# A change to a kernel

A Trainium2 kernel in raw Bass. Each change is traced through the code before it is run; then its result is given, and at the end why.

## The inputs

The reference program's inputs, by name, type and shape:

~~~text
x: float32 [6250, 128]
src: int32 [106250]
dst: int32 [106250]
edge_attr_20: float32 [106250, 20]
edge_weight: float32 [106250]
L0_gnn_phi_w1: float32 [3, 256, 256]
L0_gnn_phi_b1: float32 [3, 256]
L0_gnn_phi_w2: float32 [3, 256, 128]
L0_gnn_phi_b2: float32 [3, 128]
L0_gnn_psi_w1: float32 [3, 128, 256]
L0_gnn_psi_b1: float32 [3, 256]
L0_gnn_psi_w2: float32 [3, 256, 128]
L0_gnn_psi_b2: float32 [3, 128]
L0_gnn_proj_w: float32 [128, 128]
L0_gnn_proj_b: float32 [128]
L1_gnn_W_in2f: float32 [128, 128]
L1_gnn_W_f1: float32 [20, 128]
L1_gnn_b_f1: float32 [128]
L1_gnn_W_f2: float32 [128, 128]
L1_gnn_b_f2: float32 [128]
L1_gnn_W_o1: float32 [128, 128]
L1_gnn_b_o1: float32 [128]
L1_gnn_W_o2: float32 [128, 128]
L1_gnn_b_o2: float32 [128]
~~~

## The kernel

This version passes the check below. Parts that the changes do not touch are left out, as marked.

~~~python
import numpy as np
import concourse.bass as bass
from concourse import mybir
from contextlib import ExitStack
F32 = mybir.dt.float32
BF16 = mybir.dt.bfloat16
I32 = mybir.dt.int32
ALU = mybir.AluOpType
ACT = mybir.ActivationFunctionType
P = 128
NODES, EDGES, D, H, RBF, LAYERS = 6250, 106250, 128, 256, 20, 3
TILES = 4
GROUP = TILES * P
UNROLL = 4
GROUPS = -(-EDGES // (GROUP * UNROLL)) * UNROLL
AHEAD = 4
TABLE = (GROUPS + AHEAD) * TILES
WIN = 42
WIN3 = 3 * WIN
CHUNK = 512
CHUNKS = -(-NODES // CHUNK)
NPAD = CHUNK * CHUNKS
CT = CHUNK // P
NB = -(-NODES // P)
# ... lines 25 to 28 left out
PER_CHUNK = STEPS // CHUNKS
# ... lines 30 to 39 left out
def build(nc, xT, xN, src, dst, rcut, fT, phi_w1, phi_b1, phi_w2, phi_b2, psi_w1, psi_b1, psi_w2,
          psi_b2, psi_b2_last, proj_w, proj_b, w_in2f, w_f1, b_f1, w_f2, b_f2, w_o1, b_o1, w_o2, b_o2, out):
    ctx = ExitStack()
    with ctx:
# ... lines 44 to 47 left out
        def sem(name):
            return ctx.enter_context(nc.semaphore(name))
# ... lines 50 to 53 left out
        rel_d = nc.dram_tensor("relative_targets", [GROUPS + AHEAD, GROUP], BF16, kind="Internal").ap()
        sorted_d = nc.dram_tensor("sorted_messages", [(SPARE + NB) * GROUP, ROW], F32, kind="Internal").ap()
        w1 = sb("w1", [P, LAYERS, 2 * H])
# ... lines 57 to 59 left out
        b1_bc = sb("b1_bc", [P, LAYERS, H])
# ... lines 61 to 74 left out
        bf2_row = sb("bf2_row", [P, D])
        bf2_3 = sb("bf2_3", [P, D], BF16)
        first_row = sb("first_row", [P, P])
        ones = sb("ones", [P, P])
        ones_b = sb("ones_b", [P, P], BF16)
        ident = sb("ident", [P, P])
# ... lines 81 to 83 left out
        dst_f = sb("dst_f", [P, TABLE])
        base_i = sb("base_i", [1, GROUPS + AHEAD], I32)
        outside = sb("outside", [P, 1])
        outside_i = sb("outside_i", [P, 1], I32)
        far_i = sb("far_i", [P, 3], I32)
        far_f = sb("far_f", [P, 4])
# ... lines 90 to 93 left out
        G = sb("G", [P, UNROLL, TILES * H])
# ... lines 95 to 98 left out
        M = sb("M", [P, 2, TILES * H])
        agg = sb("agg", [P, 3, NPAD])
        inv = sb("inv", [P, NPAD])
        hT = sb("hT", [P, NPAD])
# ... lines 103 to 108 left out
        rstd = sb("rstd", [P, CHUNKS * CT])
        x1 = inv[:, :].rearrange("p (t d) -> p t d", d=D)
        rel_w = inv[:, 0:REL_BLOCKS * P // 2].bitcast(BF16).rearrange("p (b e) -> p b e", e=P)
        node_i = inv[:, 3 * GROUP:3 * GROUP + 1].bitcast(I32)
        m_b = G[:, 0, 0:CHUNK]
        t_b = G[:, 0, CHUNK:2 * CHUNK]
        u_b = G[:, 1, :].rearrange("p (h n) -> p h n", h=2)
        r_b = G[:, 2, 0:CHUNK]
        xres = G[:, 2, CHUNK:2 * CHUNK]
        h_b = G[:, 3, 0:CHUNK]
# ... lines 119 to 126 stand in the diff
        y_b = x_b
        far_B = G[:, 0, 0:H]
        far_A3 = G[:, 1, 0:3 * H // 2].bitcast(BF16).rearrange("p (c f) -> p c f", c=3)
        far_hf3 = G[:, 1, 0:3 * D // 2].bitcast(BF16).rearrange("p (c f) -> p c f", c=3)
        far_hot = G[:, 2, 0:CHUNK]
        far_iota = G[:, 3, 0:CHUNK]
        far_m = M[:, 0, 0:H]
        far_hf = M[:, 0, 0:D]
        zone = agg[:, 1:3, :].rearrange("p a n -> p (a n)")
        taken = [0]
        def part(n, dt=F32):
            at = taken[0]
# ... lines 139 to 172 left out
        PX = ps("PX", [P, 4, 512])
        PO = ps("PO", [P, 2, 512])
        PT = ps("PT", [P, 2, 512])
        tab_bank = [PO, PT]
        s_w = sem("weights_in")
        s_tab = sem("edge_tables_in")
        s_pool0 = sem("pool_constants")
        s_c = sem("vector_constants")
        s_bb = sem("bases_spread")
        s_bf2 = sem("bias_split_step")
        s_os = sem("outside_step")
        s_osum = sem("outside_summed")
        s_far_dst = sem("far_dst_in")
        s_far_idx = sem("far_indices")
# ... lines 187 to 209 left out
        s_zero = sem("agg_zeroed")
        s_z = sem("z_ready")
        s_t = sem("vector_step")
        s_m = sem("mean_ready")
# ... lines 214 to 220 stand in the diff
        s_prc = sem("projection_copied")
# ... lines 222 to 229 stand in the diff
        s_y = sem("y_ready")
        s_var = sem("variances_ready")
# ... lines 232 to 277 left out
        s_o2 = sem("o2_ready")
        s_oy = sem("residual_added")
# ... lines 280 to 286 stand in the diff
            return eng.value_load(outside_i[0:1, 0:1], min_val=0, max_val=P * TABLE) > 0
        chunk = lambda k: bass.ds(k * CHUNK, CHUNK)
        @block.sync
# ... lines 290 to 300 stand in the diff
                (pw[:, :], proj_w), (pb_col[:, :], proj_b),
                (win2f[:, :], w_in2f), (wf1[:, :], w_f1), (wf2[:, :], w_f2),
                (wo1[:, :], w_o1), (wo2[:, :], w_o2), (bf1_col[:, :], b_f1), (bo1_col[:, :], b_o1),
                (bo2_bc[:, :], b_o2.to_broadcast([P, D])),
                (c2_bc[:, :], psi_b2_last.to_broadcast([P, D])),
# ... lines 306 to 309 left out
            assert len(loads) == N_W
            for to, of in loads:
                sp.dma_start(to, of).then_inc(s_w, 16)
            sp.wait_ge(s_pool0, 1)
            sp.dma_start(bf2_row[0:3, :], b_f2.to_broadcast([3, D])).then_inc(s_w, 16)
            def store_tables(n, k):
                for half in range(2):
                    q = (n * CHUNKS + k) * 2 + half
                    r = k * CT + 2 * half
                    sp.wait_ge(s_bev, q + 1)
                    sp.dma_start(B_d[n][bass.ds(r * P, 2 * P), :].rearrange("(t p) f -> p t f", p=P),
                                 Bst[:, half, :, :]).then_inc(s_store[half], 16)
# ... lines 322 to 327 left out
            def stored(eng, n):
                for half in range(2):
                    eng.wait_ge(s_store[half], (n + 1) * CHUNKS * 32)
            def load_window(l, g, u):
# ... lines 332 to 336 left out
                sp.dma_start(A3[:, u, 0:width], table[bass.ds(b * 3, WIN3), :]).then_inc(s_win[u], 16)
            def load_rel(g, u):
                sp.dma_start(rel[:, u, :], rel_d[bass.ds(g, 1), :].to_broadcast([WIN3, GROUP])).then_inc(s_rel[u], 16)
            with nc.allow_non_contiguous_dma(reason="rows of a table"):
                sp.wait_ge(s_relw, 2)
                by_tile = rel_d.rearrange("g (j e) -> (g j) e", e=P)
                full = TABLE - REL_REST
                sp.dma_start(by_tile[0:full, :].rearrange("(b p) e -> p b e", p=P),
                             rel_w[:, 0:full // P, :]).then_inc(s_relst, 16)
                sp.dma_start(by_tile[full:TABLE, :], rel_w[0:REL_REST, full // P, :]).then_inc(s_relst, 16)
                sp.wait_ge(s_relst, 32)
                for c in range(2):
# ... lines 349 to 355 stand in the diff
                        load_window(l, u, u)
                        load_rel(u + 2, (u + 2) % UNROLL)
# ... lines 358 to 361 left out
                    with sp.If(any_outside(sp)):
                        sp.wait_ge(s_acc, (l + 1) * GROUPS)
                        with sp.Fori(1, EDGE_TILES + 1, 1) as t:
                            sp.wait_ge(s_far_idx, l * EDGE_TILES + t)
                            sp.dma_start(far_i[:, 0:1], dst[:, bass.ds(t - 1, 1)]).then_inc(s_far_dst, 16)
# ... lines 367 to 428 left out
        def _(pool):
            pool.memset(bf2_row[:, :], 0.0).then_inc(s_pool0, 1)
            pool.memset(first_row[:, :], 0.0).then_inc(s_pool0, 1)
            pool.memset(ident[:, :], 0.0).then_inc(s_pool0, 1)
            pool.memset(ones[:, :], 1.0).then_inc(s_pool0, 1)
# ... lines 434 to 443 left out
            pool.affine_select(out=below[:, :], in_=below[:, :], compare_op=ALU.is_ge, fill=0.0,
                               base=-1, pattern=[[1, P]], channel_multiplier=-1).then_inc(s_pool0, 1)
            pool.affine_select(out=not_below[:, :], in_=not_below[:, :], compare_op=ALU.is_ge, fill=0.0,
                               base=0, pattern=[[-1, P]], channel_multiplier=1).then_inc(s_pool0, 1)
# ... lines 448 to 462 stand in the diff
                    c = l * GROUPS + i * UNROLL + u
                    if u % 2 == 0:
                        pool.wait_ge(s_idx, l * (GROUPS // 2) + i * 2 + u // 2 + (1 if l < LAYERS else 3))
                    if l < LAYERS and not (isinstance(c, int) and c < UNROLL):
# ... lines 467 to 470 left out
                    for j in range(TILES):
                        at = bass.IndirectOffsetOnAxis(ap=idx[:, u * TILES + j:u * TILES + j + 1], axis=0)
                        if l < LAYERS:
                            pool.indirect_dma_start(
                                out=G[:, u, j * H:(j + 1) * H], out_offset=None, in_=B_d[l][:, :], in_offset=at).then_inc(s_G[u], 16)
# ... lines 476 to 482 stand in the diff
                    pool.wait_ge(s_store[half], (l + 1) * CHUNKS * 32)
                rows_in_out(l, 0)
                with pool.Fori(1, GROUPS // UNROLL, 1) as i:
                    rows_in_out(l, i)
                with pool.If(any_outside(pool)):
                    pool.wait_ge(s_acc, (l + 1) * GROUPS)
                    pool.iota(far_iota, pattern=[[1, CHUNK]], base=0, channel_multiplier=0,
                              allow_small_or_imprecise_dtypes=True).then_inc(s_far_iota, 1)
                    with pool.Fori(0, EDGE_TILES, 1) as t:
                        pool.wait_ge(s_far_idx, l * EDGE_TILES + t + 2)
# ... lines 493 to 514 left out
            def mask_prefixes(k, first=False):
                for n in range(PER_CHUNK):
                    at = k * PER_CHUNK + n
# ... lines 518 to 520 left out
                    pool.tensor_tensor(out=picked[:, n % 2, :, :], in0=one_bucket[:, n % 4, :, :],
                                       in1=prefix[:, n % 2, :].unsqueeze(1).to_broadcast([P, STEP, NB]),
                                       op=ALU.mult).then_inc(s_mul, 1)
                pool.wait_ge(s_hs, 3 * k + 3)
                pool.tensor_tensor(out=H3st[:, :, 2, :], in0=xres_t, in1=H3st[:, :, 1, :],
                                   op=ALU.subtract).then_inc(s_hlo, 1)
# ... lines 527 to 530 left out
            with pool.If(any_outside(pool)):
                pool.wait_ge(s_xres, 32 * CHUNKS)
                with pool.Fori(0, EDGE_TILES, 1) as t:
                    pool.wait_ge(s_far_idx, LAYERS * EDGE_TILES + t + 2)
# ... lines 535 to 541 left out
            with pool.Fori(1, GROUPS // UNROLL, 1) as i:
                rows_in_out(LAYERS, i)
# ... lines 544 to 558 stand in the diff
                act.activation(M[:, u % 2, :], M[:, u % 2, :], ACT.Relu).then_inc(s_M, 1)
            def node_step(l, k, first=False):
# ... lines 561 to 564 left out
                if l == 0:
                    act.wait_ge(s_pr, k + 1)
                    if not first:
                        act.wait_ge(s_h, k)
                    act.activation(xres, PX[:, 1, :], ACT.Copy).then_inc(s_prc, 1)
# ... lines 570 to 589 stand in the diff
                with act.Fori(1, GROUPS // UNROLL, 1) as i:
                    for u in range(UNROLL):
                        edge_step(l, i * UNROLL + u, u)
                node_step(l, 0, first=True)
                with act.Fori(1, CHUNKS, 1) as k:
                    node_step(l, k)
# ... lines 596 to 607 stand in the diff
                for n in range(PER_CHUNK):
                    at = k * PER_CHUNK + n
                    act.wait_ge(s_pre, at + 1)
                    if not (first and n < 2):
                        act.wait_ge(s_mul, at - 1)
                    act.activation(prefix[:, n % 2, :], PX[:, 3, 0:NB], ACT.Copy).then_inc(s_ps, 1)
                    to = act.value_load(zero_list[0:1, bass.ds(at, 1)], min_val=0, max_val=SPARE + NB - 1)
                    act.dma_start(sorted_d[bass.ds(to * GROUP, GROUP), :].rearrange("(t p) w -> p t w", p=P),
                                  zero_rows.unsqueeze(1).to_broadcast([P, TILES, ROW])).then_inc(s_clear, 16)
# ... lines 617 to 671 left out
            act.wait_ge(s_var, 2)
# ... lines 673 to 705 stand in the diff
                pe.wait_ge(s_hot, c + 1)
                if not (isinstance(c, int) and c < 2):
                    pe.wait_ge(s_acc, c - 1)
                for h in range(2):
                    for j in range(TILES):
                        mm = pe.matmul(PO[:, s, h * WIN:(h + 1) * WIN], M[:, s, j * H + h * P:j * H + (h + 1) * P],
                                       hot[:, u4, j, :], start=(j == 0), stop=(j == TILES - 1))
                if l == 0:
                    for j in range(TILES):
                        mm = pe.matmul(PO[:, s, 2 * WIN:3 * WIN], ones_b[:, :],
                                       hot[:, u4, j, :].bitcast(BF16)[:, 1::2],
                                       start=(j == 0), stop=(j == TILES - 1))
                mm.then_inc(s_seg, 1)
            def edge_step(l, i, u, first=False):
# ... lines 720 to 724 left out
                for j in range(TILES):
                    mm = pe.matmul(PX[:, 2 * (u % 2) + j // 2, (j % 2) * H:(j % 2 + 1) * H],
# ... lines 727 to 730 left out
            def edge_sums(l, k):
                for h in range(2):
                    mm = pe.matmul(PX[:, 0, :], w2[:, l, h, :], agg[:, h, chunk(k)], start=h == 0, stop=h == 1)
                mm.then_inc(s_z, 1)
            def node_step(l, k, first=False, last=False):
# ... lines 736 to 739 left out
                for h in range(2):
                    mm = pe.matmul(PX[:, 1 + h, :], v1[:, l, h * P:(h + 1) * P], m_b, start=True, stop=True)
                mm.then_inc(s_u, 1)
# ... lines 743 to 745 left out
                if l == 0:
                    pe.matmul(PX[:, 1, :], pw[:, :], hT[:, chunk(k)], start=True, stop=True).then_inc(s_pr, 1)
                if l < LAYERS - 1 and not first:
                    tables(l + 1, k - 1)
                if l < LAYERS - 1:
                    for h in range(2):
                        mm = pe.matmul(PX[:, 3, :], v2[:, l, h, :], u_b[:, h, :], start=h == 0, stop=h == 1)
                else:
                    if not first:
                        pe.wait_ge(s_y, k)
                    for t in range(CT):
                        for h in range(2):
# ... lines 758 to 768 stand in the diff
                for u in range(UNROLL):
# ... lines 770 to 775 left out
                with pe.If(any_outside(pe)):
                    sums = 3 if l == 0 else 2
                    with pe.Fori(0, EDGE_TILES, 1) as t:
                        with pe.Fori(0, CHUNKS, 1) as k:
                            n = (l * EDGE_TILES + t) * CHUNKS + k
                            pe.wait_ge(s_far_hot, n + 1)
                            for h in range(2):
                                mm = pe.matmul(PX[:, h, :], far_m[:, h * P:(h + 1) * P], far_hot,
                                               start=True, stop=True)
                            if l == 0:
                                mm = pe.matmul(PX[:, 2, :], ones[:, :], far_hot, start=True, stop=True)
                            mm.then_inc(s_far_seg, 1)
# ... lines 788 to 813 left out
            def sort_step(n, s):
                pe.wait_ge(s_ob, n + 1)
                for t in range(STEP):
                    mm = pe.matmul(PX[:, 3, 0:NB], below[:, :], one_bucket[:, s, t, :],
# ... lines 818 to 820 left out
                for t in range(STEP):
                    mm = pe.matmul(PX[:, 3, 0:NB], not_below[:, :], one_bucket[:, s, t, :],
                                   start=False, stop=True, skip_group_check=True)
                mm.then_inc(s_cum, 1)
            with pe.Fori(0, CHUNKS, 1) as k:
                pe.wait_ge(s_x1, k + 1)
                for t in range(CT):
                    mm = pe.transpose(PX[:, 0, t * P:(t + 1) * P], x_b[:, t * D:(t + 1) * D], ident[:, :])
                mm.then_inc(s_x1p, 1)
                for n in range(PER_CHUNK):
                    if n == 2:
                        pe.wait_ge(s_x1T, k + 1)
                        for t in range(CT):
                            mm = pe.matmul(PX[:, 1, t * D:(t + 1) * D], m_b[:, t * P:(t + 1) * P], win2f[:, :],
# ... lines 835 to 837 left out
            def filter_step(i, u):
# ... lines 839 to 849 left out
                for j in range(TILES):
                    mm = pe.matmul(PO[:, u % 2, j * D:(j + 1) * D], hotT[:, u % 2, j * P:(j + 1) * P],
# ... lines 852 to 857 left out
                for j in range(TILES):
                    mm = pe.matmul(PX[:, 2 + u % 2, j * D:(j + 1) * D], sp_b[:, u % 2, j * P:(j + 1) * P],
# ... lines 860 to 870 left out
            def sum_sorted(i, u):
# ... lines 872 to 875 left out
                for j in range(TILES):
                    mm = pe.matmul(PX[:, u % 3, 0:P], sorted_rows[:, u, j, 0:D], hot128[:, u % 2, j, :],
# ... lines 878 to 885 left out
            def out_hidden(k):
                pe.matmul(PX[:, 0, :], wo1[:, :], agg[:, 0, chunk(k)], start=True, stop=True).then_inc(s_o1, 1)
            def out_product(k, first=False):
# ... lines 889 to 891 left out
                for t in range(CT):
                    mm = pe.matmul(PX[:, 3, t * D:(t + 1) * D], sp_b[:, 0, t * P:(t + 1) * P], wo2[:, :],
                                   start=True, stop=True)
                mm.then_inc(s_o2, 1)
# ... lines 896 to 904 left out
                out_product(k)
# ... lines 906 to 917 stand in the diff
                ins.then_inc(s_bf2, 1)
                dve.wait_ge(s_bf2, bf2_steps[0])
# ... lines 920 to 970 stand in the diff
                    dve.tensor_copy(far_i[:, 2:3], src_t[:, bass.ds(t, 1)])
                dve.tensor_scalar(far_i[:, 1:2], far_i[:, 0:1], 0, None, ALU.max)
            def far_edges(l):
                with dve.If(any_outside(dve)):
                    dve.wait_ge(s_acc, (l + 1) * GROUPS)
                    dve.wait_ge(s_far_iota, l + 1)
                    with dve.Fori(0, EDGE_TILES, 1) as t:
# ... lines 978 to 981 left out
                        dve.tensor_scalar(far_f[:, 1:2], dst_f[:, bass.ds(t, 1)], 0.0, None,
                                          ALU.is_lt).then_inc(s_far_step, 1)
                        dve.wait_ge(s_far_step, step + 1)
                        dve.scalar_tensor_tensor(out=far_f[:, 2:3], in0=dst_f[:, bass.ds(t, 1)],
                                                 scalar=float(WIN), in1=far_f[:, 1:2],
                                                 op0=ALU.is_ge, op1=ALU.add).then_inc(s_far_step, 1)
# ... lines 988 to 1003 left out
                        with dve.Fori(0, CHUNKS, 1) as k:
# ... lines 1005 to 1010 left out
                            for h in range(3 if l == 0 else 2):
                                part_sum = agg[:, h, bass.ds(k * CHUNK, CHUNK)]
                                last = dve.tensor_tensor(out=part_sum, in0=part_sum, in1=PX[:, h, :], op=ALU.add)
                            last.then_inc(s_far_acc, 1)
                            dve.wait_ge(s_far_acc, m + 1)
            def far_filter_rows():
                def tile(t):
                    far_indices(LAYERS * EDGE_TILES + t, t, by_source=False)
                    dve.tensor_copy(far_f[:, 0:1], far_i[:, 0:1]).then_inc(s_far_idx, 1)
                    dve.wait_ge(s_far_rows[LAYERS], 16 * (t + 1))
                    if not (isinstance(t, int) and t < 1):
# ... lines 1022 to 1027 left out
                    dve.wait_ge(s_far_hf, t + 1)
                with dve.If(any_outside(dve)):
# ... lines 1030 to 1052 stand in the diff
                if not (isinstance(c, int) and c < 2):
                    dve.wait_ge(s_X, c - 1)
                dve.tensor_scalar(hotT[:, u % 2, :], rel[:, u % UNROLL, :], node_of[0:WIN3, :], None,
                                  ALU.is_equal).then_inc(s_hotT, 1)
            def build_hot(c, g, u4):
                if not (isinstance(c, int) and c < UNROLL):
                    dve.wait_ge(s_seg, c - UNROLL + 1)
                dve.tensor_tensor(out=hot[:, u4, :, :],
                                  in0=iota1[:, :].unsqueeze(1).to_broadcast([P, TILES, WIN]),
                                  in1=dst_f[:, bass.ds(g * TILES, TILES)].unsqueeze(2).to_broadcast([P, TILES, WIN]),
# ... lines 1063 to 1092 left out
            def statistics(k, n):
                for t in range(CT):
                    last = dve.bn_stats(st4[:, t, :], y_b[:, t * D:(t + 1) * D])
# ... lines 1096 to 1125 left out
            def normalise(k, tiles):
                for t in range(tiles):
                    row = inv[:, bass.ds((k * CT + t) * D, D)]
                    last = dve.tensor_scalar(row, row, mean[:, bass.ds(k * CT + t, 1)],
                                             rstd[:, bass.ds(k * CT + t, 1)], ALU.subtract, ALU.mult)
                return last
            def means(l, k):
                kk = l * CHUNKS + k
                dve.wait_ge(s_z, kk + 1)
                dve.scalar_tensor_tensor(out=t_b, in0=agg[:, 2, chunk(k)], scalar=b2_col[:, l:l + 1],
                                         in1=PX[:, 0, :], op0=ALU.mult, op1=ALU.add).then_inc(s_t, 1)
                dve.wait_ge(s_t, 1 + kk + 1)
                dve.tensor_tensor(out=m_b, in0=t_b, in1=inv[:, chunk(k)], op=ALU.mult).then_inc(s_m, 1)
            def node_step(l, k, first=False, last=False):
                kk = l * CHUNKS + k
                if not last:
                    if l == 0:
                        dve.wait_ge(s_inv, k + 2)
# ... lines 1144 to 1150 stand in the diff
                    if l == 0:
                        if not first:
                            dve.wait_ge(s_keep, k)
                        dve.wait_ge(s_prc, k + 1)
                        dve.scalar_tensor_tensor(out=h_b, in0=xres, scalar=pb_col[:, 0:1],
                                                 in1=r_b, op0=ALU.add, op1=ALU.add).then_inc(s_h, 1)
                    else:
                        dve.wait_ge(s_keep, CHUNKS)
                        dve.tensor_tensor(out=h_b, in0=hT[:, chunk(k)], in1=r_b, op=ALU.add).then_inc(s_h, 1)
                    if l == 0 and not (isinstance(k, int) and k >= CHUNKS - 2):
                        dve.reciprocal(inv[:, bass.ds((k + 2) * CHUNK, CHUNK)],
                                       inv[:, bass.ds((k + 2) * CHUNK, CHUNK)]).then_inc(s_inv, 1)
                else:
# ... lines 1164 to 1166 left out
                    dve.tensor_tensor(out=by_node(r_b), in0=by_node(PX[:, 3, :]),
                                      in1=c2_bc[:, :].unsqueeze(1).to_broadcast([P, CT, D]),
                                      op=ALU.add).then_inc(s_r, 1)
                    dve.wait_ge(s_r, kk + 1)
# ... lines 1171 to 1184 stand in the diff
                    edge_step(l, 0, u, behind=u >= 2)
                with dve.Fori(1, GROUPS // UNROLL, 1) as i:
# ... lines 1187 to 1191 left out
                if l == 0:
                    dve.wait_ge(s_acc, GROUPS)
                    dve.tensor_scalar(inv[:, :], agg[:, 2, :], 1.0, None, ALU.max).then_inc(s_t, 1)
                    dve.wait_ge(s_t, 1)
                if l == 0:
                    for k in range(2):
                        dve.reciprocal(inv[:, chunk(k)], inv[:, chunk(k)]).then_inc(s_inv, 1)
# ... lines 1199 to 1201 left out
                with dve.Fori(1, CHUNKS - 2, 1) as k:
                    node_step(l, k)
# ... lines 1204 to 1210 stand in the diff
                normalise(k, CT).then_inc(s_nx, 1)
                dve.wait_ge(s_nx, k + 1)
                dve.tensor_copy(x_b, inv[:, chunk(k)]).then_inc(s_x1, 1)
# ... lines 1214 to 1217 left out
            def remainder(k):
                dve.wait_ge(s_hs, 3 * k + 1)
                dve.tensor_tensor(out=xres_t, in0=hf, in1=H3st[:, :, 0, :], op=ALU.subtract).then_inc(s_hs, 1)
# ... lines 1221 to 1247 left out
            for b in range(NB):
                dve.tensor_scalar(same_b, bucket_b, float(b), 0.0, ALU.is_equal, ALU.add,
                                  accum_out=many[:, b:b + 1]).then_inc(s_cnt, 1)
# ... lines 1251 to 1261 left out
            after(dve.tensor_tensor(out=starts, in0=summed, in1=groups_b, op=ALU.subtract))
            after(dve.tensor_scalar(starts, starts, float(GROUP), None, ALU.mult))
# ... lines 1264 to 1270 stand in the diff
            after(dve.scalar_tensor_tensor(out=head, in0=head, scalar=float(SPARE), in1=iota_b[:, :],
                                           op0=ALU.add, op1=ALU.add))
# ... lines 1273 to 1277 left out
            dve.tensor_scalar(M[0:NB, 0, 0:SORTED], iota_t[0:NB, :], col_end[0:NB, :], None,
                              ALU.is_ge).then_inc(s_mask, 1)
# ... lines 1280 to 1304 left out
            def steps_of_chunk(k, first=False, last=False):
                for n in range(PER_CHUNK):
                    at = k * PER_CHUNK + n
# ... lines 1308 to 1452 left out
~~~

## The check

Each version is built for the chip and then run in the instruction-level simulator with its race detector on. The run must end, and the outputs must be finite and agree with the reference within bounds. A version can fail by a data race, a semaphore race, a deadlock, NaN or inf, wrong values, a read of memory that it has not written, or a refusal by the build. The simulator fills memory that was never written with NaN and refuses most reads of bytes that still belong to an earlier tile.

## Change 1, to the kernel above

~~~diff
--- before.py
+++ after.py
@@ -119,8 +119,7 @@
         x_b = G[:, 3, CHUNK:2 * CHUNK]
         xres_t = xres.rearrange("p (t d) -> p t d", d=D)
         Bst = M[:, :, 0:2 * H].rearrange("p s (t f) -> p s t f", t=2)
-        Af = M[:, 0, 2 * H:4 * H].rearrange("p (t f) -> p t f", t=2)
-        Ar = M[:, 1, 2 * H:4 * H].rearrange("p (t f) -> p t f", t=2)
+        Ar = M[:, :, 2 * H:4 * H].rearrange("p s (t f) -> p s t f", t=2)
         A3st = sb("A3st", [P, 2, 2, 3, H], BF16)
         H3st = A3st[:, 0, :, :, :].rearrange("p t c f -> p (t c f)").rearrange(
             "p (t c f) -> p t c f", t=CT, c=3)
@@ -214,7 +213,6 @@
         s_u = sem("u_ready")
         s_ur = sem("u_relu")
         s_v = sem("v_ready")
-        s_x0 = sem("x_chunk_copied")
         s_r = sem("psi_relu_ready")
         s_inv = sem("inverse_counts")
         s_pr = sem("residual_projected")
@@ -222,8 +220,12 @@
         s_h = sem("h_ready")
         s_tp = sem("table_product")
         s_bev = sem("B_rows_copied")
-        s_at = sem("A_split_step")
-        s_am = sem("A_two_parts")
+        s_at = sem("A_first_part")
+        s_ar = sem("A_remainder")
+        s_am = sem("A_second_part")
+        s_first = sem("first_weights_in")
+        s_xT = sem("x_columns_in")
+        s_w1 = sem("phi_weights_ready")
         s_lo = sem("A_third_part")
         s_store = [sem(f"table_stored{i}") for i in range(2)]
         s_xres = sem("x_rows_in")
@@ -280,7 +282,9 @@
         s_y2 = sem("y2_ready")
         s_norm = sem("rows_normed")
         s_out = sem("rows_out")
-        N_W = 24
+        N_W = 23
+        EARLY = 2 * CHUNK
+        table_part = lambda half, part: tab_bank[half][:, part, :].rearrange("p (t f) -> p t f", t=2)
         block = ctx.enter_context(nc.Block())
         def any_outside(eng):
             eng.wait_ge(s_os, 6)
@@ -290,11 +294,15 @@
         def _(sp):
             sp.dma_start(src_t[:, :], src).then_inc(s_tab, 16)
             sp.dma_start(G[:, 0, 0:TABLE].bitcast(I32), dst).then_inc(s_tab, 16)
-            sp.dma_start(hT[:, :], xT).then_inc(s_tab, 16)
+            sp.dma_start(w1[:, 0, 0:H], phi_w1[0, 0:P, :]).then_inc(s_first, 16)
+            sp.dma_start(w1[:, 0, H:2 * H], phi_w1[0, P:2 * P, :]).then_inc(s_first, 16)
+            sp.dma_start(hT[:, 0:EARLY], xT[:, 0:EARLY]).then_inc(s_first, 16)
+            sp.dma_start(b1_bc[:, :, :], phi_b1.rearrange("(a l) f -> a l f", a=1).to_broadcast(
+                [P, LAYERS, H])).then_inc(s_first, 16)
+            sp.dma_start(hT[:, EARLY:NPAD], xT[:, EARLY:NPAD]).then_inc(s_xT, 16)
             loads = [
-                (w1[:, :, 0:H], phi_w1[:, 0:P, :].rearrange("l p f -> p l f")),
-                (w1[:, :, H:2 * H], phi_w1[:, P:2 * P, :].rearrange("l p f -> p l f")),
-                (b1_bc[:, :, :], phi_b1.rearrange("(a l) f -> a l f", a=1).to_broadcast([P, LAYERS, H])),
+                (w1[:, 1:LAYERS, 0:H], phi_w1[1:LAYERS, 0:P, :].rearrange("l p f -> p l f")),
+                (w1[:, 1:LAYERS, H:2 * H], phi_w1[1:LAYERS, P:2 * P, :].rearrange("l p f -> p l f")),
                 (v1[:, :, :], psi_w1.rearrange("l p f -> p l f")),
                 (b2_col[:, :], phi_b2), (c2_col[:, :], psi_b2),
                 (c1_col[:, :, :], psi_b1),
@@ -349,7 +357,7 @@
                     load_rel(c, c)
                 with sp.Fori(0, CHUNKS, 1) as k:
                     store_tables(0, k)
-                sp.wait_ge(s_c, 6)
+                sp.wait_ge(s_c, 5)
                 for l in range(LAYERS):
                     stored(sp, l)
                     for u in range(UNROLL):
@@ -448,15 +456,18 @@
             pool.affine_select(out=ident[:, :], in_=ident[:, :], compare_op=ALU.not_equal, fill=1.0,
                                base=0, pattern=[[-1, P]], channel_multiplier=1).then_inc(s_pool0, 1)
             pool.memset(first_row[0:1, :], 1.0).then_inc(s_pool0, 1)
-            pool.memset(agg[:, :, :], 0.0).then_inc(s_zero, 1)
             last_row = pool.alloc_register("last_row")
             row_before = pool.alloc_register("row_before")
             pool.reg_mov(row_before, NPAD - 2)
+            agg_flat = agg[:, :, :].rearrange("p a n -> p (a n)")
+            piece = 3 * NPAD // (2 * CHUNKS)
             def third_part(n, k):
                 for half in range(2):
                     q = (n * CHUNKS + k) * 2 + half
+                    if n == 0:
+                        pool.memset(agg_flat[:, q * piece:(q + 1) * piece], 0.0).then_inc(s_zero, 1)
                     pool.wait_ge(s_am, q + 1)
-                    pool.tensor_tensor(out=A3st[:, half, :, 2, :], in0=Ar, in1=A3st[:, half, :, 1, :],
+                    pool.tensor_tensor(out=A3st[:, half, :, 2, :], in0=Ar[:, half, :, :], in1=A3st[:, half, :, 1, :],
                                        op=ALU.subtract).then_inc(s_lo, 1)
             def rows_in_out(l, i):
                 for u in range(UNROLL):
@@ -476,7 +487,7 @@
                         else:
                             pool.indirect_dma_start(
                                 out=sorted_d[:, :], out_offset=at, in_=rows[:, u, j, :], in_offset=None).then_inc(s_G[u], 16)
-            with pool.Fori(0, CHUNKS, 1) as k:
+            for k in range(CHUNKS):
                 third_part(0, k)
             for l in range(LAYERS):
                 for half in range(2):
@@ -544,15 +555,17 @@
         @block.scalar
         def _(act):
             act.preload_act_table_set("natural_log_exp_and_others")
-            act.wait_ge(s_w, 16 * (N_W + 1))
-            act.wait_ge(s_c, 6)
-            def copy_B(n, k):
+            def two_parts(n, k):
                 for half in range(2):
                     q = (n * CHUNKS + k) * 2 + half
-                    act.wait_ge(s_at, 3 * q + 1)
+                    act.wait_ge(s_tp, q + 1)
                     if not (isinstance(q, int) and q < 2):
                         act.wait_ge(s_store[half], (n * CHUNKS + k) * 32)
-                    act.activation(Bst[:, half, :, :], tab_bank[half][:, :, H:2 * H], ACT.Copy).then_inc(s_bev, 1)
+                    act.activation(A3st[:, half, :, 0, :], table_part(half, 0), ACT.Copy).then_inc(s_at, 1)
+                for half in range(2):
+                    q = (n * CHUNKS + k) * 2 + half
+                    act.wait_ge(s_ar, q + 1)
+                    act.activation(A3st[:, half, :, 1, :], Ar[:, half, :, :], ACT.Copy).then_inc(s_am, 1)
             def edge_step(l, g, u):
                 c = l * GROUPS + g
                 act.wait_ge(s_add, c + 1)
@@ -570,20 +583,13 @@
                 if l < LAYERS - 1 and not first:
                     if l == 0:
                         keep(k - 1)
-                    copy_B(l + 1, k - 1)
+                    two_parts(l + 1, k - 1)
             def keep(k):
                 act.wait_ge(s_h, k + 1)
                 act.activation(hT[:, chunk(k)], h_b, ACT.Copy).then_inc(s_keep, 1)
-            act.wait_ge(s_tab, 48)
-            act.activation(h_b, hT[:, 0:CHUNK], ACT.Copy).then_inc(s_x0, 1)
-            act.wait_ge(s_tp, 2)
-            act.activation(h_b, hT[:, CHUNK:2 * CHUNK], ACT.Copy).then_inc(s_x0, 1)
-            copy_B(0, 0)
-            with act.Fori(1, CHUNKS - 1, 1) as k:
-                act.wait_ge(s_tp, 2 * k + 2)
-                act.activation(h_b, hT[:, bass.ds((k + 1) * CHUNK, CHUNK)], ACT.Copy).then_inc(s_x0, 1)
-                copy_B(0, k)
-            copy_B(0, CHUNKS - 1)
+            for k in range(CHUNKS):
+                two_parts(0, k)
+            act.wait_ge(s_w, 16 * (N_W + 1))
             for l in range(LAYERS):
                 for u in range(UNROLL):
                     edge_step(l, u, u)
@@ -596,12 +602,12 @@
                 if l == 0:
                     keep(CHUNKS - 1)
                 if l < LAYERS - 1:
-                    copy_B(l + 1, CHUNKS - 1)
+                    two_parts(l + 1, CHUNKS - 1)
             act.wait_ge(s_var, 1)
             act.activation(std[:, :], veps[:, :], ACT.Sqrt).then_inc(s_std, 1)
             act.preload_act_table_set("natural_log_exp_and_others")
             act.wait_ge(s_list, 1)
-            act.wait_ge(s_zero, 3 + (2 * LAYERS - 1) * CHUNKS)
+            act.wait_ge(s_zero, 2 + (2 * LAYERS + 1) * CHUNKS)
             def copies_of_chunk(k, first=False):
                 act.wait_ge(s_x1p, k + 1)
                 act.activation(m_b, PX[:, 0, :], ACT.Copy).then_inc(s_x1T, 1)
@@ -673,33 +679,29 @@
             act.activation(std[:, :], veps[:, :], ACT.Sqrt).then_inc(s_std, 1)
         @block.tensor
         def _(pe):
-            pe.wait_ge(s_w, 16 * (N_W + 1))
             pe.wait_ge(s_pool0, 14)
-            pe.wait_ge(s_c, 3)
-            last = pe.matmul(PX[:, 0, 0:GROUPS + AHEAD], first_row[:, :], dst_f[:, 0:TABLE:TILES],
-                             start=True, stop=True).then_inc(s_bb, 1)
-            pe.wait_ge(s_c, 6)
+            pe.wait_ge(s_c, 1)
+            pe.matmul(PX[:, 0, 0:GROUPS + AHEAD], first_row[:, :], dst_f[:, 0:TABLE:TILES],
+                      start=True, stop=True).then_inc(s_bb, 1)
+            pe.wait_ge(s_c, 5)
             for b in range(REL_BLOCKS):
                 wide = min(P, TABLE - b * P)
                 last = pe.transpose(PX[0:wide, 2 + b // 4, b % 4 * P:(b % 4 + 1) * P], dst_f[:, b * P:b * P + wide],
                                     ident[:, :])
             last.then_inc(s_relT, 1)
-            pe.wait_ge(s_os, 5)
-            pe.matmul(PX[:, 1, 0:1], ones[:, :], outside[:, :], start=True, stop=True).then_inc(s_osum, 1)
             def tables(n, k):
-                if n == 0:
-                    pe.wait_ge(s_x0, k + 1)
-                else:
+                if n > 0:
                     pe.wait_ge(s_h, (n - 1) * CHUNKS + k + 1)
                 for half in range(2):
                     q = (n * CHUNKS + k) * 2 + half
                     if not (isinstance(q, int) and q < 2):
                         pe.wait_ge(s_bev, q - 1)
-                        pe.wait_ge(s_am, q - 1)
-                    for t in range(2):
-                        mm = pe.matmul(tab_bank[half][:, t, :],
-                                       h_b[:, (2 * half + t) * P:(2 * half + t + 1) * P],
-                                       w1[:, n, :], start=True, stop=True)
+                        pe.wait_ge(s_ar, q - 1)
+                    for t in range(2 * half, 2 * half + 2):
+                        nodes = hT[:, (k * CT + t) * P:(k * CT + t + 1) * P] if n == 0 else h_b[:, t * P:(t + 1) * P]
+                        for part in range(2):
+                            mm = pe.matmul(tab_bank[half][:, part, t % 2 * H:(t % 2 + 1) * H], nodes,
+                                           w1[:, n, part * H:(part + 1) * H], start=True, stop=True)
                     mm.then_inc(s_tp, 1)
             def sum_messages(l, c, s, u4):
                 pe.wait_ge(s_M, c + 1)
@@ -758,11 +760,17 @@
                             mm = pe.matmul(PX[:, 3, t * D:(t + 1) * D], u_b[:, h, t * P:(t + 1) * P],
                                            v2[:, l, h, :], start=h == 0, stop=h == 1)
                 mm.then_inc(s_v, 1)
-            pe.wait_ge(s_c, 6)
+            pe.wait_ge(s_first, 64)
+            pe.wait_ge(s_w1, 1)
+            for k in range(CHUNKS):
+                if k * CHUNK == EARLY:
+                    pe.wait_ge(s_xT, 16)
+                tables(0, k)
+            pe.wait_ge(s_os, 5)
+            pe.matmul(PX[:, 1, 0:1], ones[:, :], outside[:, :], start=True, stop=True).then_inc(s_osum, 1)
             pe.wait_ge(s_os, 6)
-            tables(0, 0)
-            with pe.Fori(1, CHUNKS, 1) as k:
-                tables(0, k)
+            pe.wait_ge(s_w, 16 * (N_W + 1))
+            pe.wait_ge(s_w1, 2)
             pe.wait_ge(s_bev, 2 * CHUNKS)
             pe.wait_ge(s_am, 2 * CHUNKS)
             for l in range(LAYERS):
@@ -906,12 +914,9 @@
             out_product(CHUNKS - 1)
         @block.vector
         def _(dve):
-            dve.wait_ge(s_w, 16 * (N_W + 1))
-            dve.wait_ge(s_tab, 48)
+            dve.wait_ge(s_tab, 32)
             dve.wait_ge(s_pool0, 14)
             dve.tensor_copy(dst_f[:, :], G[:, 0, 0:TABLE].bitcast(I32)).then_inc(s_c, 1)
-            dve.tensor_tensor(out=w1[:, :, 0:H], in0=w1[:, :, 0:H], in1=w1[:, :, H:2 * H],
-                              op=ALU.subtract).then_inc(s_c, 1)
             bf2_steps = [0]
             def after_bf2(ins):
                 bf2_steps[0] += 1
@@ -920,51 +925,57 @@
             dve.tensor_copy(ones_b[:, :], ones[:, :])
             dve.tensor_scalar(node_i, node_of[:, :], float(43691), None, ALU.mult).then_inc(s_c, 1)
             dve.tensor_copy(idx[:, :], src_t[:, 0:UNROLL * TILES]).then_inc(s_idx, 2)
-            dve.wait_ge(s_c, 3)
+            dve.wait_ge(s_c, 2)
             after_bf2(dve.tensor_scalar(node_i, node_i, 17, None, ALU.arith_shift_right))
             after_bf2(dve.tensor_copy(node_of[:, :], node_i))
-            parts, left = (M[:, 0, 0:2 * D].bitcast(BF16).rearrange("p (c d) -> p c d", c=4)[:, c, :]
-                           for c in range(2)), M[:, 1, 0:D]
-            high, mid = parts
-            chosen = M[:, 1, D:2 * D]
-            after_bf2(dve.tensor_copy(high, bf2_row[:, :]))
-            after_bf2(dve.tensor_tensor(out=left, in0=bf2_row[:, :], in1=high, op=ALU.subtract))
-            after_bf2(dve.tensor_copy(mid, left))
-            after_bf2(dve.tensor_tensor(out=left, in0=left, in1=mid, op=ALU.subtract))
-            after_bf2(dve.tensor_scalar(chosen, high, ident[:, 0:1], None, ALU.mult))
-            after_bf2(dve.scalar_tensor_tensor(out=chosen, in0=mid, scalar=ident[:, 1:2], in1=chosen,
-                                               op0=ALU.mult, op1=ALU.add))
-            after_bf2(dve.scalar_tensor_tensor(out=bf2_3[:, :], in0=left, scalar=ident[:, 2:3], in1=chosen,
-                                               op0=ALU.mult, op1=ALU.add))
             dve.wait_ge(s_bb, 1)
             bases = PX[:, 0, 0:GROUPS + AHEAD]
             dve.tensor_copy(base_i[:, :], bases[0:1, :]).then_inc(s_c, 1)
             dve.tensor_copy(G[:, 1, 0:GROUPS + AHEAD], bases).then_inc(s_c, 1)
-            dve.wait_ge(s_c, 5)
-            by_tile = dst_f[:, :].rearrange("p (g j) -> p g j", j=TILES)
-            real, below0, out_f = M[:, 0, 0:TABLE], M[:, 1, 0:TABLE], G[:, 2, 0:TABLE]
+            real, below0, out_f = (inv[:, at:at + TABLE] for at in (2 * TABLE, 3 * TABLE, 4 * TABLE))
             dve.tensor_scalar(real, dst_f[:, :], 0.0, None, ALU.is_ge).then_inc(s_os, 1)
             dve.wait_ge(s_os, 1)
+            dve.wait_ge(s_c, 4)
+            by_tile = dst_f[:, :].rearrange("p (g j) -> p g j", j=TILES)
             dve.tensor_tensor(out=by_tile, in0=by_tile,
                               in1=G[:, 1, 0:GROUPS + AHEAD].unsqueeze(2).to_broadcast([P, GROUPS + AHEAD, TILES]),
                               op=ALU.subtract).then_inc(s_c, 1)
-            dve.wait_ge(s_c, 6)
-            dve.tensor_scalar(below0, dst_f[:, :], 0.0, None, ALU.is_lt).then_inc(s_os, 1)
-            dve.wait_ge(s_os, 2)
-            dve.scalar_tensor_tensor(out=out_f, in0=dst_f[:, :], scalar=float(WIN), in1=below0,
-                                     op0=ALU.is_ge, op1=ALU.add).then_inc(s_os, 1)
-            dve.wait_ge(s_os, 3)
-            dve.tensor_tensor(out=out_f, in0=out_f, in1=real, op=ALU.mult).then_inc(s_os, 1)
-            dve.wait_ge(s_os, 4)
-            dve.tensor_scalar(real, out_f, 1.0, 0.0, ALU.mult, ALU.add, accum_out=outside[:, :]).then_inc(s_os, 1)
+            dve.wait_ge(s_first, 64)
+            dve.tensor_tensor(out=w1[:, 0, 0:H], in0=w1[:, 0, 0:H], in1=w1[:, 0, H:2 * H],
+                              op=ALU.subtract).then_inc(s_w1, 1)
             dve.wait_ge(s_relT, 1)
             blocks = PX[:, 2:4, :].rearrange("p b (t e) -> p (b t) e", e=P)
             dve.tensor_copy(rel_w[:, 0:REL_BLOCKS - 1, :], blocks[:, 0:REL_BLOCKS - 1, :]).then_inc(s_relw, 1)
             dve.tensor_copy(rel_w[0:REL_REST, REL_BLOCKS - 1, :],
                             blocks[0:REL_REST, REL_BLOCKS - 1, :]).then_inc(s_relw, 1)
-            dve.wait_ge(s_osum, 1)
-            dve.tensor_copy(outside_i[:, :], PX[:, 1, 0:1]).then_inc(s_os, 1)
-            dve.tensor_copy(far_f[:, 0:1], outside[:, :]).then_inc(s_far_idx, 1)
+            def outside_windows():
+                dve.wait_ge(s_c, 5)
+                dve.tensor_scalar(below0, dst_f[:, :], 0.0, None, ALU.is_lt).then_inc(s_os, 1)
+                dve.wait_ge(s_os, 2)
+                dve.scalar_tensor_tensor(out=out_f, in0=dst_f[:, :], scalar=float(WIN), in1=below0,
+                                         op0=ALU.is_ge, op1=ALU.add).then_inc(s_os, 1)
+                dve.wait_ge(s_os, 3)
+                dve.tensor_tensor(out=out_f, in0=out_f, in1=real, op=ALU.mult).then_inc(s_os, 1)
+                dve.wait_ge(s_os, 4)
+                dve.tensor_scalar(real, out_f, 1.0, 0.0, ALU.mult, ALU.add,
+                                  accum_out=outside[:, :]).then_inc(s_os, 1)
+                dve.wait_ge(s_osum, 1)
+                dve.tensor_copy(outside_i[:, :], PX[:, 1, 0:1]).then_inc(s_os, 1)
+                dve.tensor_copy(far_f[:, 0:1], outside[:, :]).then_inc(s_far_idx, 1)
+            def bias_parts():
+                at = 5 * TABLE
+                parts = inv[:, at:at + D].bitcast(BF16).rearrange("p (c d) -> p c d", c=2)
+                left, chosen = inv[:, at + D:at + 2 * D], inv[:, at + 2 * D:at + 3 * D]
+                high, mid = parts[:, 0, :], parts[:, 1, :]
+                after_bf2(dve.tensor_copy(high, bf2_row[:, :]))
+                after_bf2(dve.tensor_tensor(out=left, in0=bf2_row[:, :], in1=high, op=ALU.subtract))
+                after_bf2(dve.tensor_copy(mid, left))
+                after_bf2(dve.tensor_tensor(out=left, in0=left, in1=mid, op=ALU.subtract))
+                after_bf2(dve.tensor_scalar(chosen, high, ident[:, 0:1], None, ALU.mult))
+                after_bf2(dve.scalar_tensor_tensor(out=chosen, in0=mid, scalar=ident[:, 1:2], in1=chosen,
+                                                   op0=ALU.mult, op1=ALU.add))
+                after_bf2(dve.scalar_tensor_tensor(out=bf2_3[:, :], in0=left, scalar=ident[:, 2:3], in1=chosen,
+                                                   op0=ALU.mult, op1=ALU.add))
             def far_indices(n, t, by_source=True):
                 dve.wait_ge(s_far_dst, 16 * (n + 1))
                 if by_source:
@@ -1030,23 +1041,20 @@
                     tile(0)
                     with dve.Fori(1, EDGE_TILES, 1) as t:
                         tile(t)
-            def split_A(n, k):
+            def split_tables(n, k):
                 for half in range(2):
                     tt = n * CHUNKS + k
                     q = tt * 2 + half
                     dve.wait_ge(s_tp, q + 1)
-                    dve.tensor_tensor(out=Af, in0=tab_bank[half][:, :, 0:H],
-                                      in1=b1_bc[:, n:n + 1, :].to_broadcast([P, 2, H]), op=ALU.add).then_inc(s_at, 1)
                     if not (isinstance(q, int) and q < 2):
                         dve.wait_ge(s_store[half], tt * 32)
-                    dve.wait_ge(s_at, q * 3 + 1)
-                    dve.tensor_copy(A3st[:, half, :, 0, :], Af).then_inc(s_at, 1)
-                    dve.wait_ge(s_at, q * 3 + 2)
-                    if not (isinstance(q, int) and q < 1):
-                        dve.wait_ge(s_lo, q)
-                    dve.tensor_tensor(out=Ar, in0=Af, in1=A3st[:, half, :, 0, :], op=ALU.subtract).then_inc(s_at, 1)
-                    dve.wait_ge(s_at, q * 3 + 3)
-                    dve.tensor_copy(A3st[:, half, :, 1, :], Ar).then_inc(s_am, 1)
+                    dve.tensor_tensor(out=Bst[:, half, :, :], in0=table_part(half, 1),
+                                      in1=b1_bc[:, n:n + 1, :].to_broadcast([P, 2, H]), op=ALU.add).then_inc(s_bev, 1)
+                    dve.wait_ge(s_at, q + 1)
+                    if not (isinstance(q, int) and q < 2):
+                        dve.wait_ge(s_lo, q - 1)
+                    dve.tensor_tensor(out=Ar[:, half, :, :], in0=table_part(half, 0),
+                                      in1=A3st[:, half, :, 0, :], op=ALU.subtract).then_inc(s_ar, 1)
             def build_hotT(l, i, u):
                 c = l * GROUPS + i * UNROLL + u
                 dve.wait_ge(s_rel[u % UNROLL], (l * (GROUPS // UNROLL) + i + u // UNROLL + 1) * 16)
@@ -1144,7 +1152,7 @@
                     means(l, k + 1)
                 if l < LAYERS - 1:
                     if not first:
-                        split_A(l + 1, k - 1)
+                        split_tables(l + 1, k - 1)
                     dve.wait_ge(s_v, kk + 1)
                     dve.tensor_scalar(r_b, PX[:, 3, :], c2_col[:, l:l + 1], 0.0, ALU.add, ALU.max).then_inc(s_r, 1)
                     dve.wait_ge(s_r, kk + 1)
@@ -1171,14 +1179,18 @@
                     dve.tensor_tensor(out=y_b, in0=r_b, in1=xres, op=ALU.add).then_inc(s_y, 1)
                     dve.wait_ge(s_y, k + 1)
                     statistics(k, k)
-            split_A(0, 0)
-            with dve.Fori(1, CHUNKS, 1) as k:
-                split_A(0, k)
+            for k in range(CHUNKS):
+                split_tables(0, k)
+            outside_windows()
+            dve.wait_ge(s_w, 16 * (N_W + 1))
+            dve.tensor_tensor(out=w1[:, 1:LAYERS, 0:H], in0=w1[:, 1:LAYERS, 0:H], in1=w1[:, 1:LAYERS, H:2 * H],
+                              op=ALU.subtract).then_inc(s_w1, 1)
+            bias_parts()
             for u in range(2):
                 build_hotT(0, 0, u)
                 build_hot(u, u, u)
             for l in range(LAYERS):
-                dve.wait_ge(s_zero, 1 + 2 * l * CHUNKS)
+                dve.wait_ge(s_zero, 2 * (l + 1) * CHUNKS)
                 for half in range(2):
                     dve.wait_ge(s_store[half], (l + 1) * CHUNKS * 32)
                 for u in range(UNROLL):
@@ -1204,7 +1216,7 @@
                 node_step(l, CHUNKS - 2)
                 node_step(l, CHUNKS - 1, last=True)
                 if l < LAYERS - 1:
-                    split_A(l + 1, CHUNKS - 1)
+                    split_tables(l + 1, CHUNKS - 1)
             inverse_std(0)
             hf = PX[:, 1, :].rearrange("p (t d) -> p t d", d=D)
             def x1_rows(k):
@@ -1264,7 +1276,7 @@
             dve.tensor_scalar(full, groups_b, 1.0, None, ALU.min).then_inc(s_start, 1)
             dve.wait_ge(s_start, 1)
             head = zero_list_f[:, 0:NB]
-            dve.wait_ge(s_zero, 3 + (2 * LAYERS - 1) * CHUNKS)
+            dve.wait_ge(s_zero, 2 + (2 * LAYERS + 1) * CHUNKS)
             after(dve.scalar_tensor_tensor(out=head, in0=summed, scalar=-float(SPARE + 1), in1=iota_b[:, :],
                                            op0=ALU.add, op1=ALU.subtract))
             after(dve.tensor_tensor(out=head, in0=head, in1=full, op=ALU.mult))
~~~

### Trace

1. Inventory, in diff order.
 - `Af` is dropped; `Ar` becomes M[:, :, 512:1024], one slot per half.
 - `s_x0` is removed; `s_ar`, `s_first`, `s_xT`, `s_w1` are added; `s_at`, `s_am` get new meanings. N_W goes 24→23, and `EARLY` and `table_part` are new.
 - SP: layer-0 `w1`, `b1_bc` and the first 1024 columns of `hT` count on `s_first`, the rest of `hT` on `s_xT`. SP's `s_c` wait goes 6→5.
 - Pool: the agg memset is cut into pieces inside an unrolled `third_part`.
 - ACT: `two_parts` replaces `copy_B`; the `h_b` copies go.
 - PE: bank layout is by part, tables read `hT` directly, and the outside sum moves after the tables.
 - DVE: scratch moves to `inv`; `split_tables`, `outside_windows`, `bias_parts` and the `s_zero` constants change.

2. Constants. CHUNKS=13, NPAD=6656, GROUPS=208, TABLE=848. `REL_BLOCKS` is on an unprinted line, but 848 columns in blocks of 128 give 7, the last with 80 rows.

3. Load counts. Three `w1`/`b1` entries become two, so 24−1=23 agrees with `assert len(loads) == N_W`. With `bf2_row` the total is 24·16, which the `16 * (N_W + 1)` waits ask for. `s_tab` has two DMAs and is waited at 32. `s_first` has four and is waited at 64. All are full totals, so no partial DMA count is trusted.

4. `s_c`. The order is now dst_f 1, node_i 2, base_i 3, G bases 4, by_tile 5. PE's wait for 1 covers dst_f, and DVE cannot rewrite dst_f until `dve.wait_ge(s_bb, 1)`. Could node_i's increment meet PE's wait for 1 instead? Both come from VectorE, whose queue the Trainium skill's PSUM page calls strict FIFO, so the first increment belongs to dst_f. `dve.wait_ge(s_c, 4)` precedes the bases subtraction, and PE waits 5 before using its result.

5. Scratch in `inv`. `rel_w` takes 0:448, node_i 1536, real 1696:2544, below0 2544:3392, out_f 3392:4240, bias parts 4240:4368, left to 4496, chosen to 4624. These are disjoint and inside 6656. 128 fp32 columns bitcast to 256 bf16, which c=2, d=128 needs. The full write `dve.tensor_scalar(inv[:, :], agg[:, 2, :]...)` follows `s_acc` at GROUPS, after all of these; `rel_w`'s DMA reads were waited by SP at `s_relst` 32 before the `rel` loads that feed DVE.

6. Removed early waits. DVE no longer starts with `s_w`. Before its new wait it reads src_t and dst (`s_tab`), the pool constants (14) and layer-0 w1 and b1 (`s_first` 64). `bias_parts` needs bf2_row and comes after `dve.wait_ge(s_w, ...)`. ACT's table copies need no weights; its `s_w` wait stands before the layers. PE's `s_w` wait is before the layers too, with `s_w1` at 2 for layers 1 and 2. The first writer of node_of is left out; nothing printed places it among the DMAs.

7. PE tables. k=0 and 1 read hT columns 0:1024, exactly EARLY; at k=2 `k * CHUNK == EARLY` waits `s_xT`. k=12 reads up to 6656. For n=1, t runs 0,1 then 2,3 over `h_b`, behind `s_h`. Outputs are 256 fp32 columns in bank `part`, at offsets 0 and 256. Does the second start in one bank harm the first? The PSUM page says such a start clears bits, not data, and neither product accumulates further.

8. PSUM readers. Bank part 1 is read by DVE (`s_bev`); part 0 by ACT (`s_at`), then by DVE after `dve.wait_ge(s_at, q + 1)`. So ACT and DVE never share part 0 at once. PE at q=2 waits s_bev≥1 and s_ar≥1, meaning q=0 done; at q=25 it needs 24, meaning q=23. `s_ar` carries ACT's read with it. `s_tp` is on the last of four in-order matmuls. Before the layers PE waits `s_am` at 26, which implies s_ar and s_at.

9. SBUF slots. ACT rewrites A3st component 0 at q≥2 after `s_store[half]` reaches tt·32; for chunk 1 that is 32, B store plus A store. DVE rewrites Bst behind the same count. Ar at q waits s_lo≥q−1, i.e. Pool finished q−2; Pool waited `s_am` for q−2, so ACT's read is finished too. The SP lines that send A3st are left out; the third part follows am, ar and at, so a wait on `s_lo` covers every component.

10. Cycle check. Chunk 0: PE gives tp 1,2. DVE writes B and waits at 1; ACT makes both firsts without needing DVE. DVE gives ar 1, then bev and ar 2; ACT gives both seconds; Pool zeroes a piece, waits am and gives lo. SP stores and chunk 1 opens. In a middle node step k, ACT's relu and residual copy precede `two_parts`, PE's projection precedes `tables`, and DVE's `split_tables` waits only on these. `h_b` for k is written after both tp counts of k−1. No ring appears. A last chunk after the loops gives q=50,51 in layer 2's table, with the same formulas.

11. Tail of setup. PE finishes tables(0,·), then waits s_os 5; DVE finishes `split_tables` and gives 2..5, waits osum, gives 6. PE proceeds after 6, so PX bank 1 and, by DVE order, PX banks 2,3 are read out before edge steps write PX.

12. Zeroing. piece = 3·6656/26 = 768, and 26·768 covers agg exactly. Old waits 1, 27, 53 become 26, 52, 78, each up by 25; the final 68 becomes 93, also up by 25. DVE's first accumulation follows its 26. `q` is a plain integer for n=0 because the loop was unrolled.

13. Arithmetic and operands. The bias moves from A to B; each edge takes A, B and the bias once, so in-window sums match. Edges outside the window still take a B row. DVE instructions each have one PSUM input; Pool sees SBUF only; ACT writes bf16 to SBUF. `part` as a loop variable is local to `tables`.

14. G reuse. Pool's first gathers overwrite dst and bases in G, but `s_store` depends on bev, which follows those reads on DVE; outside-window scratch is no longer in G.

15. Weighing. The riskiest new access is PE refilling part 0, now read by two engines; `pe.wait_ge(s_ar, q - 1)` closes it through `s_at`. Residual risk is an unprinted use of `Af` or an old `s_c`, `s_tab` or `s_zero` count. The forecast is a pass.

Verdict before the run: it passes the check (chance of passing: 83 in 100).

### Result

The version passed the check. It also gave the right result on a Trainium2 chip.

## Why change 1 passed

A near version failed with a data race:

~~~text
PsumBankConflict: PSUM bank conflict (core 0): Activation READ(PO) and the earlier DVE READ(PO) both use PSUM bank 4, partitions 0-31, and nothing orders them: the earlier instruction is DVE instruction #14 and engine Activation is only synchronized with DVE instructions through #11.
Prior Instruction I-4938 : DVE TensorTensor wait:S[table_product]>=1 out=[dt.float32@M_set:[[2048, 128], [1, 512]]] in=[dt.float32@PO_set+256:[[1024, 128], [512, 2], [1, 256]], dt.float32@b1_bc_set:[[768, 128], [0, 2], [1, 256]]] op=AluOpType.add  update:S[B_rows_copied]++1
[cut]
~~~

From that version to this one:

~~~diff
--- before.py
+++ after.py
@@ -285,4 +285,5 @@
         N_W = 23
         EARLY = 2 * CHUNK
+        table_part = lambda half, part: tab_bank[half][:, part, :].rearrange("p (t f) -> p t f", t=2)
         block = ctx.enter_context(nc.Block())
         def any_outside(eng):
@@ -561,5 +562,5 @@
                     if not (isinstance(q, int) and q < 2):
                         act.wait_ge(s_store[half], (n * CHUNKS + k) * 32)
-                    act.activation(A3st[:, half, :, 0, :], tab_bank[half][:, :, 0:H], ACT.Copy).then_inc(s_at, 1)
+                    act.activation(A3st[:, half, :, 0, :], table_part(half, 0), ACT.Copy).then_inc(s_at, 1)
                 for half in range(2):
                     q = (n * CHUNKS + k) * 2 + half
@@ -699,5 +700,7 @@
                     for t in range(2 * half, 2 * half + 2):
                         nodes = hT[:, (k * CT + t) * P:(k * CT + t + 1) * P] if n == 0 else h_b[:, t * P:(t + 1) * P]
-                        mm = pe.matmul(tab_bank[half][:, t % 2, :], nodes, w1[:, n, :], start=True, stop=True)
+                        for part in range(2):
+                            mm = pe.matmul(tab_bank[half][:, part, t % 2 * H:(t % 2 + 1) * H], nodes,
+                                           w1[:, n, part * H:(part + 1) * H], start=True, stop=True)
                     mm.then_inc(s_tp, 1)
             def sum_messages(l, c, s, u4):
@@ -1046,10 +1049,10 @@
                     if not (isinstance(q, int) and q < 2):
                         dve.wait_ge(s_store[half], tt * 32)
-                    dve.tensor_tensor(out=Bst[:, half, :, :], in0=tab_bank[half][:, :, H:2 * H],
+                    dve.tensor_tensor(out=Bst[:, half, :, :], in0=table_part(half, 1),
                                       in1=b1_bc[:, n:n + 1, :].to_broadcast([P, 2, H]), op=ALU.add).then_inc(s_bev, 1)
                     dve.wait_ge(s_at, q + 1)
                     if not (isinstance(q, int) and q < 2):
                         dve.wait_ge(s_lo, q - 1)
-                    dve.tensor_tensor(out=Ar[:, half, :, :], in0=tab_bank[half][:, :, 0:H],
+                    dve.tensor_tensor(out=Ar[:, half, :, :], in0=table_part(half, 0),
                                       in1=A3st[:, half, :, 0, :], op=ALU.subtract).then_inc(s_ar, 1)
             def build_hotT(l, i, u):
~~~

The easiest place to break is the pair of reads that follow one `s_tp` count. `two_parts` on ACT and the B add on DVE both start at `s_tp` ≥ q + 1, with nothing between them.

They are safe because PE now writes each part to its own bank, `tab_bank[half][:, part, t % 2 * H:(t % 2 + 1) * H]`. ACT takes `table_part(half, 0)` and DVE takes `table_part(half, 1)`. DVE reads part 0 only after `dve.wait_ge(s_at, q + 1)`, and PE refills after `s_bev` and `s_ar` reach q − 1.

The near version put one tile per bank, with A in columns 0:H and B in H:2 * H, so both engines read both banks. Its message prints the DVE read as `PO_set+256` with update `B_rows_copied`, which is the B add. The ACT read of PO is not printed in full; likely it is the `s_at` copy of `0:H`.

The deciding rule is on the Trainium skill's PSUM page: ScalarE and VectorE reads of one bank and quadrant collide even at disjoint columns. The message applies it to bank 4, partitions 0-31. The kernel before the change avoided this by `act.wait_ge(s_at, 3 * q + 1)`, which followed DVE's read.

The trace in hindsight. Step 8 decided it: part 1 is read by DVE, part 0 by ACT and then by DVE behind `s_at`, so the two engines do not meet in a bank.

Step 10 is false in "q=50,51 in layer 2's table". With the trace's own numbering from 0, n=2 ends at q = (2·13 + 12)·2 = 76 and 77; 50 and 51 close the table of n=1. The formulas hold for both. The same step's "waits only on these" is too narrow: from q = 2 on, `split_tables` also waits on `s_store` and `s_lo`, counts owed by the chunk before, as step 9 says; no ring follows from them.

Steps 6, 9 and 13 leaned on left-out lines: the first writer of `node_of`, SP's store of `A3st`, and the edge sums. The pass in the simulator and the right result on the chip settle the doubt in step 15 about leftover uses of `Af` or old counts for the runs made.

To carry over. When a change lets ScalarE and VectorE read one matmul result at the same time, check which PSUM bank each read falls in, not only its columns, and find the wait that orders any bank that both read.
